# Last output tile's expert product, combine and store split into two column halves

A Trainium2 kernel in raw Bass, reviewed for correctness before it was run.

## The reference

~~~python
import numpy as np
import jax
import jax.numpy as jnp
def _softmax(x, axis=-1):
    return jax.nn.softmax(x, axis=axis)
def _gelu(x):
    return jax.nn.gelu(x, approximate=True)
def _silu(x):
    return jax.nn.silu(x)
def _sigmoid(x):
    return jax.nn.sigmoid(x)
def _layernorm(x, axis=-1, eps=1e-05):
    m = jnp.mean(x, axis=axis, keepdims=True)
    v = jnp.var(x, axis=axis, keepdims=True)
    return (x - m) / jnp.sqrt(v + eps)
def _scatter_add(tgt, idx, src, axis=0):
    return tgt.at[idx].add(src)
def _segment_sum(src, seg, n):
    return jax.ops.segment_sum(src, seg, n)
kernel_name = 'mk_adaln_ffn_d1_seqx_r4_50c2d7'
def setup_inputs(seed: int=0):
    np.random.seed(seed)
    _w = jnp.asarray
    def _rec_inputs():
        import jax
        import jax.numpy as jnp
        _rk = jax.random.key(seed)
        x = -1.394e-06 + 0.9999 * jax.random.normal(jax.random.fold_in(_rk, 1), (16, 256, 512), jnp.float32)
        _lenS = 256 - jax.random.randint(jax.random.fold_in(_rk, 7), (16,), 0, max(1, 256 // 4) + 1, jnp.int32)
        _lenS2 = 256 - jax.random.randint(jax.random.fold_in(_rk, 8), (16,), 0, max(1, 256 // 4) + 1, jnp.int32)
        cond_2048 = -0.00499425 + 1.0058 * jax.random.normal(jax.random.fold_in(_rk, 11), (16, 512), jnp.float32)
        return (x, cond_2048)
    x, cond_2048 = _rec_inputs()
    def _L0_cond_setup():
        import jax, jax.numpy as jnp
        import numpy as np
        B, T, D = (16, 128, 512)
        key = jax.random.key(seed)
        k0, k1, k2, k3 = jax.random.split(key, 4)
        scale = 1.0 / np.sqrt(D)
        return {'initial_state': jax.random.normal(k0, (B, D), jnp.float32), 'inputs': jax.random.normal(k1, (B, T, D), jnp.float32), 'W_ih': jax.random.normal(k2, (D, 3 * D), jnp.float32) * scale, 'W_hh': jax.random.normal(k3, (D, 3 * D), jnp.float32) * scale, 'b_ih': jnp.zeros((3 * D,), jnp.float32), 'b_hh': jnp.zeros((3 * D,), jnp.float32)}
    _L0_cond_all = _L0_cond_setup()
    _L0_cond_in = {k: v for k, v in _L0_cond_all.items() if k in ('W_ih', 'W_hh', 'b_ih', 'b_hh')}
    del _L0_cond_all
    def _L0_ffn_setup():
        import jax, jax.numpy as jnp
        import numpy as np
        NUM_EXPERTS = 16
        C = 1.0
        key = jax.random.key(seed)
        k1, k2, k3 = jax.random.split(key, 3)
        b, s, h = (4, 512, 512)
        return {'x': jax.random.normal(k1, (b, s, h), dtype=jnp.float32), 'router_w': jax.random.normal(k2, (h, NUM_EXPERTS), dtype=jnp.float32) * 0.02, 'router_b': jnp.zeros((NUM_EXPERTS,), dtype=jnp.float32), 'expert_w': jax.random.normal(k3, (h, h), dtype=jnp.float32) * 0.02, 'expert_b': jnp.zeros((h,), dtype=jnp.float32)}
    _L0_ffn_all = _L0_ffn_setup()
    _L0_ffn_in = {k: v for k, v in _L0_ffn_all.items() if k in ('router_w', 'router_b', 'expert_w', 'expert_b')}
    del _L0_ffn_all
    return {'x': x, 'cond_2048': cond_2048, 'L0_cond_W_ih': _L0_cond_in['W_ih'], 'L0_cond_W_hh': _L0_cond_in['W_hh'], 'L0_cond_b_ih': _L0_cond_in['b_ih'], 'L0_cond_b_hh': _L0_cond_in['b_hh'], 'L0_ffn_router_w': _L0_ffn_in['router_w'], 'L0_ffn_router_b': _L0_ffn_in['router_b'], 'L0_ffn_expert_w': _L0_ffn_in['expert_w'], 'L0_ffn_expert_b': _L0_ffn_in['expert_b']}
def reference(x, cond_2048, L0_cond_W_ih, L0_cond_W_hh, L0_cond_b_ih, L0_cond_b_hh, L0_ffn_router_w, L0_ffn_router_b, L0_ffn_expert_w, L0_ffn_expert_b):
    import jax
    import jax.numpy as jnp
    def _L0_cond_ref(initial_state, inputs, W_ih, W_hh, b_ih, b_hh):
        import jax, jax.numpy as jnp
        import numpy as np
        B, T, D = (16, 128, 512)
        def cell(h, x):
            gi = x @ W_ih + b_ih
            gh = h @ W_hh + b_hh
            i_r, i_z, i_n = jnp.split(gi, 3, axis=-1)
            h_r, h_z, h_n = jnp.split(gh, 3, axis=-1)
            r = jax.nn.sigmoid(i_r + h_r)
            z = jax.nn.sigmoid(i_z + h_z)
            n = jnp.tanh(i_n + r * h_n)
            h_new = (1.0 - z) * n + z * h
            return (h_new, h_new)
        xs = jnp.swapaxes(inputs, 0, 1)
        _, hs = jax.lax.scan(cell, initial_state, xs)
        return jnp.swapaxes(hs, 0, 1)
    def _L0_ffn_ref(x, router_w, router_b, expert_w, expert_b):
        import jax, jax.numpy as jnp
        import numpy as np
        NUM_EXPERTS = 16
        C = 1.0
        b, s, h = x.shape
        bs = b * s
        k = min(int(bs * C / NUM_EXPERTS), bs)
        xf = x.reshape(bs, h)
        logits = xf @ router_w + router_b
        S = jax.nn.softmax(logits, axis=-1)
        G, idx = jax.lax.top_k(S.T, k)
        tokens = xf[idx]
        out = jnp.einsum('ekh,hd->ekd', tokens, expert_w) + expert_b
        weighted = G[..., None] * out
        y = jnp.zeros((bs, h), dtype=x.dtype).at[idx.reshape(-1)].add(weighted.reshape(-1, h))
        return y.reshape(b, s, h)
    x = x + _L0_ffn_ref(_L0_cond_ref(cond_2048, x, L0_cond_W_ih, L0_cond_W_hh, L0_cond_b_ih, L0_cond_b_hh), L0_ffn_router_w, L0_ffn_router_b, L0_ffn_expert_w, L0_ffn_expert_b)
    return x
_drawn_inputs = setup_inputs
def setup_inputs(seed=0):
    import zlib
    import numpy as np
    out = dict(_drawn_inputs(seed))
    spreads = {'L0_cond_b_ih': (0.0, 0.8),
     'L0_cond_b_hh': (0.0, 0.8),
     'L0_ffn_router_b': (0.0, 0.8),
     'L0_ffn_expert_b': (0.0, 0.718)}
    factors = {'cond_2048': 8.0, 'L0_cond_W_hh': 4.561, 'L0_ffn_router_w': 3.627}
    for name, (base, spread) in spreads.items():
        noise = np.random.default_rng([zlib.crc32(name.encode()), seed]).standard_normal(out[name].shape)
        drawn = base * np.exp(spread * noise) if base else spread * noise
        out[name] = jnp.asarray(drawn.astype(out[name].dtype))
    for name, factor in factors.items():
        out[name] = (out[name] * factor).astype(out[name].dtype)
    return out
~~~

## The kernel before

This version passed the check below.

Parts that the change does not touch are left out, as marked.

~~~python
import concourse.bass as bass
from concourse import mybir
from contextlib import ExitStack
def gru_expert_choice_kernel(nc, x, cond, w_ih, w_hh, b_ih, b_hh, router_w, router_b, expert_w, expert_b, out):
    F32, F16, BF16, U16 = mybir.dt.float32, mybir.dt.float16, mybir.dt.bfloat16, mybir.dt.uint16
    ALU = mybir.AluOpType
    ACT = mybir.ActivationFunctionType
    AX = mybir.AxisListType
    B, T, D = x.shape
    NE = router_w.shape[1]
    P = 128
    Q = 32
    J = P // Q
    K = D // P
    KH = K // 2
    G = 3
    S = Q // B
    TT = P // B
    NT = T // TT
    NB = T // S
    CAP = (B * T) // NE
    NG = 4
    NI = P // NE
    QUAD = 4
    SEG = B * NG
    HC = KH * Q
    IN, R_, Z_, HN = 0, HC, 2 * HC, 3 * HC
    GC = 4 * HC
    PAIRS = 3
    GROUP = 2 * S
    GROUPS = T // GROUP
    UPPER_ROUNDS, LOWER_ROUNDS = 14 // 2, 16 // 2
    XS = 16
    SOFT_AT, EXP_AT = [4, 5, 6, 12, 13, 14, 15], 7
    PAD = P
    IN_LOOP = 12
    UNITS = K * 4
    FIRST = 18
    PORTIONS = [4, 3, 3, 3, 3]
    TURN = GROUP * len(PORTIONS)
    BANKS = 6
    LAST_UNITS, SOFTMAX_UNITS, ROUND_UNITS, SHORT_UNITS = [3, 6, 6, 6], 20, 10, 4
    EVACUATED = 9
    IN_PSUM = IN_LOOP + EVACUATED
    PSUM_PLACES = [0, 1, 2, 3, 4, 9, 14, 18, 22, 27, 31]
    stored_tiles, psum_tiles = iter(range(IN_PSUM)), iter(range(IN_PSUM, NT))
    OUT_ORDER = [next(psum_tiles if i in PSUM_PLACES else stored_tiles) for i in range(NT)]
    FFN_LOADS = (3 + NI + K) * 16
    X_DMAS = J * S * 16
    x_blocks = x.rearrange("b (n r j) (k i c) -> n i r b (j k) c", j=J, r=S, k=K, i=J)
    x_rows = x.rearrange("b (n t) d -> n b t d", t=TT)
    out_rows = out.rearrange("b (n t) d -> n b t d", t=TT)
    ctx = ExitStack()
    with ctx:
        def sb(name, shape, dt=F32):
            return ctx.enter_context(nc.sbuf_tensor(name, shape, dt))
        def pb(name, shape):
            return ctx.enter_context(nc.psum_tensor(name, shape, F32))
        def sem(name):
            return ctx.enter_context(nc.semaphore(name))
        whh = sb("whh", [P, K, G, D])
        wih = sb("wih", [P, K, 1 + G, D])
        we = sb("we", [P, K, D])
        wr = sb("wr", [P, 2, K, Q])
        be = sb("be", [P, D])
        br = sb("br", [P, 1])
        bias = sb("bias", [P, 2, GC])
        zeros = sb("zeros", [P, SEG])
        zeros16 = sb("zeros16", [P, D], BF16)
# ... lines 70 to 85 left out
        new_n = [sb(f"new_n{a}", [P, KH, B]) for a in range(2)]
        def tile(n):
            return tok[:, PAD + n * D:PAD + (n + 1) * D]
        x_first = tile(NT - 2)
# ... lines 90 to 94 left out
        xs = sb("xs", [P, XS, D])
        def xs_tile(n):
            late = n - XS
            if late < 0:
# ... lines 99 to 129 left out
        R = sb("R", [P, SEG], F16)
# ... lines 131 to 142 left out
        weight_ps = gates[1][1][:, 2 * SEG:2 * SEG + NG * NI]
        def bank(n):
            return ffn_ps if n < IN_LOOP else ffn_ring[(n - IN_LOOP) % BANKS]
        wih_loaded = [sem(f"wih_loaded{kc}") for kc in range(K)]
# ... lines 147 to 176 left out
        p1_copied = sem("p1_copied")
        p6_done = sem("p6_done")
        p6_copied = sem("p6_copied")
        p5_done = sem("p5_done")
        p5_taken = sem("p5_taken")
        p5_added = sem("p5_added")
        p7_done = sem("p7_done")
        p7_taken = sem("p7_taken")
        p7_added = sem("p7_added")
        gh_done = [sem(f"gh_done{a}") for a in range(2)]
        th_ready = [sem(f"th_ready{a}") for a in range(2)]
        u_ready = [sem(f"u_ready{a}") for a in range(2)]
        v_ready = [sem(f"v_ready{a}") for a in range(2)]
        n_ready = [sem(f"n_ready{a}") for a in range(2)]
        zT_ready = [sem(f"zT_ready{a}") for a in range(2)]
        nT_ready = [sem(f"nT_ready{a}") for a in range(2)]
        new_n_ready = [sem(f"new_n_ready{a}") for a in range(2)]
        h_ready = [sem(f"h_ready{a}") for a in range(2)]
        half_h_ready = sem("half_h_ready")
        ffn_preset = sem("ffn_preset")
        ffn_done = sem("ffn_done")
        ffn_stored = sem("ffn_stored")
        log_done = sem("log_done")
        soft = sem("soft")
        log_taken = sem("log_taken")
        soft_exp = sem("soft_exp")
        shifted = sem("shifted")
        cand_ready = sem("cand_ready")
        cnt_own = sem("cnt_own")
        cnt_all = sem("cnt_all")
        thr_moved = sem("thr_moved")
        thr_turned = sem("thr_turned")
        key_ready = sem("key_ready")
        cnt_act = sem("cnt_act")
        reached_ready = sem("reached_ready")
        R_ready = sem("R_ready")
        R_summed = sem("R_summed")
        chosen_ready = sem("chosen_ready")
        weight_done = sem("weight_done")
        xs_loaded = [sem(f"xs_loaded{p}") for p in range(4)]
        out_ready = sem("out_ready")
        stored = sem("stored")
        ctx.enter_context(nc.allow_low_precision(reason="whole numbers of at most D, exact in float16"))
        block = ctx.enter_context(nc.Block())
        @block.sync
        def _(sp):
            def load_x(n):
                for i in range(J):
                    for r in range(S):
                        rows = slice(Q * i + B * r, Q * i + B * (r + 1))
                        sp.dma_start(x_in[rows, n % 2, :].rearrange("p (jk c) -> p jk c", c=Q),
                                     x_blocks[n, i, r]).then_inc(x_loaded[n % 2], 16)
            sp.dma_start(x_first, x_rows[0]).then_inc(first_loaded, 16)
            for kc in range(K):
                sp.dma_start(wih[:, kc, 1:, :].rearrange("p g d -> p (g d)"),
                             w_ih[kc * P:(kc + 1) * P, :]).then_inc(wih_loaded[kc], 16)
            for kc in range(K):
                sp.dma_start(whh[:, kc, :, :].rearrange("p g d -> p (g d)"),
                             w_hh[kc * P:(kc + 1) * P, :]).then_inc(whh_loaded[kc], 16)
            sp.wait_ge(whh_loaded[K - 1], 16)
            load_x(1)
            sp.wait_ge(start_zeroed, 2)
            for hi in range(2):
                sp.dma_start(wr[:, hi, :, hi * NE:(hi + 1) * NE],
                             router_w.rearrange("(k p) e -> p k e", p=P)).then_inc(ffn_w_loaded, 16)
            for i in range(NI):
                sp.dma_start(br[i * NE:(i + 1) * NE, :],
                             router_b.rearrange("(e o) -> e o", o=1)).then_inc(ffn_w_loaded, 16)
            sp.dma_start(be[:, :], expert_b.partition_broadcast(P)).then_inc(ffn_w_loaded, 16)
            def load_xs(n):
                sp.dma_start(xs_tile(n), x_rows[n]).then_inc(xs_loaded[n // 8], 16)
            for n in range(2, NT):
                if n >= 3:
                    sp.wait_ge(xT_ready, (n - 1) * K)
                load_x(n)
                if n == 2:
                    for k in range(K):
                        sp.wait_ge(h_ready[1], 4 + k)
                        sp.dma_start(we[:, k, :], expert_w[k * P:(k + 1) * P, :]).then_inc(ffn_w_loaded, 16)
                if n - 2 < XS:
                    load_xs(n - 2)
            sp.wait_ge(gh_done[1], T)
            for n in range(XS, NT):
                if n > XS:
                    sp.wait_ge(cnt_all, n - XS)
                load_xs(n)
            for i in range(0, NT, 2):
                sp.wait_ge(out_ready, i + 1)
                sp.dma_start(out_rows[OUT_ORDER[i]], tile(OUT_ORDER[i])).then_inc(stored, 16)
            sp.wait_ge(stored, NT * 16)
        @block.gpsimd
        def _(pool):
            step = 0
            def then_step(ins):
                nonlocal step
                step += 1
                ins.then_inc(masks_step, 1)
                pool.wait_ge(masks_step, step)
            def fill(out_, columns, p):
                return nc.gpsimd.affine_select(out=out_, in_=out_, pattern=[*[[0, c] for c in columns], [-1, NE]],
                                               compare_op=ALU.not_equal, fill=1.0, base=-p, channel_multiplier=1)
            nc.gpsimd.memset(ones, 1.0).then_inc(ones_ready, 1)
            then_step(nc.gpsimd.memset(ident, 0.0))
            nc.gpsimd.affine_select(out=ident, in_=ident, pattern=[[-1, P]], compare_op=ALU.not_equal, fill=1.0, base=0,
                                    channel_multiplier=1).then_inc(ident_ready, 1)
            nc.gpsimd.memset(tok[:, 0:PAD], 0.0).then_inc(pad_cleared, 1)
            then_step(nc.gpsimd.memset(same_expert[:, :], 0.0))
            then_step(nc.gpsimd.memset(before[:, :], 0.0))
            then_step(nc.gpsimd.memset(group_of[:, :], 1.0))
            for i in range(NI):
                then_step(fill(same_expert[:, :], [NI], NE * i))
# ... lines 288 to 300 left out
        def _(act):
            act.dma_start(bih[:, 0, :], b_ih.rearrange("(o g c) -> o g c", o=1, g=G)[:, 2]).then_inc(b_loaded, 16)
            act.dma_start(bih[:, 1:, :], b_ih.rearrange("(o g c) -> o g c", o=1, g=G)[:, 0:2]).then_inc(b_loaded, 16)
            act.dma_start(bhh, b_hh.rearrange("(o g c) -> o g c", o=1, g=G)).then_inc(b_loaded, 16)
            act.dma_start(h0, cond).then_inc(h0_loaded, 16)
            act.wait_ge(start_zeroed, 1)
            nc.scalar.activation(warm[:, 1:2], warm[:, 0:1], ACT.Tanh)
            def preset_bank(ps, a):
# ... lines 309 to 314 left out
            def copy_p1(g):
                act.wait_ge(p1_done, g)
                first, second = gates[2 * g % PAIRS]
                nc.scalar.activation(second[:, IN:HN], first[:, IN:HN], ACT.Copy).then_inc(p1_copied, 1)
            def copy_p6(g):
                third, fourth = gates[(2 * g + 1) % PAIRS]
                if g == 1:
                    act.wait_ge(bias_turned, 1)
                preset_bank(fourth, 1).then_inc(fourth_preset, 1)
                preset_hn(third, 0)
                act.wait_ge(p6_done, g)
                nc.scalar.activation(third[:, IN:HN], gates[2 * g % PAIRS][1][:, IN:HN], ACT.Copy).then_inc(p6_copied, 1)
            def take_p5(g):
                act.wait_ge(p5_done, g)
                nc.scalar.activation(p5[:, :], gates[(2 * g + 1) % PAIRS][1][:, IN:HN], ACT.Copy).then_inc(p5_taken, 1)
            def take_p7(g):
                act.wait_ge(p7_done, g)
                nc.scalar.activation(p7[:, :], gates[(2 * g + 1) % PAIRS][0][:, IN:HN], ACT.Copy).then_inc(p7_taken, 1)
            def tanh_rz(t, a):
                act.wait_ge(gh_done[a], t + 1)
                nc.scalar.activation(th[a][:, :, :].rearrange("p g c -> p (g c)"), gates[t // S % PAIRS][a][:, R_:HN], ACT.Tanh,
                                     scale=0.5).then_inc(th_ready[a], 1)
            def tanh_n(t, a):
                act.wait_ge(v_ready[a], t + 1)
                nc.scalar.activation(n_t[a][:, :], v[a][:, :], ACT.Tanh).then_inc(n_ready[a], 1)
            def preset_ffn(n):
                earlier = [m for m in range(min(n, IN_PSUM)) if bank(m) is bank(n)]
                if earlier:
                    act.wait_ge(ffn_stored, earlier[-1] + 1)
                nc.scalar.activation(bank(n)[:, :], be[:, :], ACT.Copy).then_inc(ffn_preset, 1)
            def store_ffn(n):
                act.wait_ge(ffn_done, n + 1)
                act.wait_ge(log_done, n // QUAD + 1)
                nc.scalar.activation(tile(n), bank(n)[:, :], ACT.Copy).then_inc(ffn_stored, 1)
            def exp_scores(g):
                act.wait_ge(shifted, g + 1)
                nc.scalar.activation(scores, scores, ACT.Exp).then_inc(soft_exp, 1)
            act.wait_ge(bias_summed, 1)
            for a in range(2):
                nc.scalar.activation(bias[:, a, :], gates[0][a][:, 0:GC], ACT.Copy).then_inc(bias_ready, 1)
            act.wait_ge(bias_ready, 2)
            for a in range(2):
                preset_bank(gates[1][a], a).then_inc(preset[a], 1)
            act.wait_ge(h0_ready, 1)
            begin_group(1)
            for t in range(T):
# ... lines 361 to 377 left out
                if t == FIRST - GROUP:
                    act.wait_ge(ffn_w_loaded, FFN_LOADS)
                    preset_ffn(0)
                n, portion = divmod(t - FIRST + GROUP, TURN)
# ... lines 382 to 394 left out
            def count_third(r, key):
                act.wait_ge(cand_ready, r)
                nc.scalar.activation(junk[2], key, ACT.Sign, bias=cand[:, 2:3],
                                     accum_out=cnt[:, 2:3]).then_inc(cnt_act, 1)
            for r in range(1, UPPER_ROUNDS + LOWER_ROUNDS + 1):
                if r == 1 or r == UPPER_ROUNDS + 1:
                    act.wait_ge(key_ready, NG if r == 1 else NG + 1)
                count_third(r, upper if r <= UPPER_ROUNDS else lower)
                if r % 2:
                    store_ffn(IN_LOOP + r // 2)
                else:
                    preset_ffn(IN_LOOP + BANKS + r // 2 - 1)
            preset_ffn(IN_LOOP + EVACUATED + BANKS - 2)
            store_ffn(IN_PSUM - 1)
            preset_ffn(IN_PSUM + BANKS - 1)
            for i in range(NT):
                if OUT_ORDER[i] >= IN_PSUM and OUT_ORDER[i] + BANKS < NT:
                    act.wait_ge(out_ready, i + 1)
                    preset_ffn(OUT_ORDER[i] + BANKS)
                if i % 2:
                    act.wait_ge(out_ready, i + 1)
                    act.dma_start(out_rows[OUT_ORDER[i]], tile(OUT_ORDER[i])).then_inc(stored, 16)
        @block.tensor
        def _(pe):
            def by_tile(w, kc, a):
                return w[:, kc, 0:G, a * HC * J:(a + 1) * HC * J].rearrange("p g (k j c) -> p j g k c", j=J, c=Q)
            def project(q, a, kc):
                for j in range(J):
                    mm = nc.tensor.matmul(gates[q][a][Q * j:Q * (j + 1), IN:HN].rearrange("b (g k c) -> b g k c", g=G, k=KH),
                                          xT[:, 0, kc, Q * q:Q * (q + 1)], by_tile(wih, kc, a)[:, j],
                                          start=False, stop=(kc == K - 1), skip_group_check=True)
                return mm
            def product(ps, rows, columns):
                for k in range(KH):
                    for j in range(J):
                        mm = nc.tensor.matmul(ps[Q * j:Q * (j + 1), IN:HN].rearrange("b (g k c) -> b g k c", g=G, k=KH),
                                              rows(k), columns(k, j), start=False, stop=(k == KH - 1), skip_group_check=True)
                return mm
            def part(half, a):
                return lambda k, j: by_tile(wih, half * KH + k, a)[:, j]
            def t3(k, j):
                return wih[:, 0:G, G, k * HC * J:(k + 1) * HC * J].rearrange("p g (k j c) -> p j g k c", j=J, c=Q)[:, j]
            def w_sum(i):
                return lambda k, j: w_sums[:, i, k, :, :].rearrange("p g (k j c) -> p j g k c", j=J, c=Q)[:, j]
            def x_part(g, block, half):
                n, first = g // 2, (g % 2 * 2 + block) * Q
                return lambda k: xT[:, n % 2, half * KH + k, first:first + Q]
# ... lines 442 to 472 left out
            def recurrent(t, a, kc):
# ... lines 474 to 484 left out
                if kc == K - 1:
                    mm.then_inc(gh_done[a], 1)
            def step(t):
                if t:
                    pe.wait_ge(h_ready[0], t)
                else:
                    pe.wait_ge(h0_ready, 1)
                if t == 0:
                    for kc in range(K):
                        pe.wait_ge(whh_loaded[kc], 16)
                        for a in range(2):
                            recurrent(t, a, kc)
                    return
                for kc in range(KH):
                    recurrent(t, 0, kc)
                if t % S == 1:
                    pe.wait_ge(v_ready[1], t)
                recurrent(t, 1, 0)
                pe.wait_ge(h_ready[1], t)
                for kc in range(KH, K):
                    recurrent(t, 0, kc)
                for kc in range(1, K):
                    recurrent(t, 1, kc)
            unit = 0
            def expert(units, widest=1):
                nonlocal unit
                last = min(unit + units, NT * UNITS)
                while unit < last:
                    n, kc, quarter = unit // UNITS, unit % UNITS // 4, unit % 4
                    width = widest if quarter == 0 and unit + widest <= last else 1
                    unit += width
                    cols = slice(quarter * P, (quarter + width) * P)
                    if kc == 0 and quarter == 0:
                        pe.wait_ge(ffn_preset, n + 1)
                    for j in range(J):
                        mm = nc.tensor.matmul(bank(n)[Q * j:Q * (j + 1), cols], tile(n)[:, kc * P + Q * j:kc * P + Q * (j + 1)],
                                              we[:, kc, cols], start=False, stop=(kc == K - 1), skip_group_check=True)
                    if kc == K - 1 and quarter + width == 4:
                        mm.then_inc(ffn_done, 1)
            def router(quad):
                g, hi = quad // 2, quad % 2
                if hi == 0 and g:
                    pe.wait_ge(log_taken, g)
                for kc in range(K):
                    if quad == NT // QUAD - 1 and kc % KH == 0:
                        pe.wait_ge(h_ready[kc // KH], T)
                    for j in range(J):
                        mm = nc.tensor.matmul(log_ps[Q * j:Q * (j + 1), g, :], wr[:, hi, kc, :],
                                              tile(quad * QUAD + j)[:, kc * P:(kc + 1) * P],
                                              start=False, stop=(kc == K - 1), skip_group_check=True)
                mm.then_inc(log_done, 1)
            def set_bits(ps):
                for j in range(J):
                    mm = nc.tensor.matmul(ps[Q * j:Q * (j + 1), :], zeros16[:, 0:Q], zeros16[:, :], start=True, stop=True,
                                          skip_group_check=True)
                return mm
            pe.wait_ge(zeros16_ready, 1)
            for ps in (ffn_ps, gates[2][0], gates[0][0], gates[0][1], gates[1][0], gates[1][1], gates[2][1],
                       log_ps[:, :, :].rearrange("p g c -> p (g c)")):
                set_bits(ps)
            pe.wait_ge(ident_ready, 1)
            pe.wait_ge(first_loaded, 16)
            for k in range(K):
                mm = nc.tensor.matmul(ffn_ps[:, k * P:(k + 1) * P], x_first[:, k * P:(k + 1) * P], ident,
                                      start=False, stop=True, skip_group_check=True)
            mm.then_inc(x_first_turned, 1)
            pe.wait_ge(h0_loaded, 16)
            for k in range(K):
                mm = nc.tensor.matmul(gates[2][0][:, k * B:(k + 1) * B], h0[:, k * P:(k + 1) * P], ident[0:B, 0:B],
                                      start=False, stop=True, skip_group_check=True)
            mm.then_inc(h0_turned, 1)
            pe.wait_ge(ones_ready, 1)
            pe.wait_ge(b_loaded, 3 * 16)
            for a in range(2):
                for b, first in ((bih, IN), (bhh, R_)):
                    for j in range(J):
                        mm = nc.tensor.matmul(gates[0][a][Q * j:Q * (j + 1), first:first + G * HC]
                                              .rearrange("b (g k c) -> b g k c", g=G, k=KH), ones,
                                              b[:, :, a * HC * J:(a + 1) * HC * J].rearrange("p g (k j c) -> p j g k c", j=J, c=Q)[:, j],
                                              start=False, stop=(b is bhh), skip_group_check=True)
            mm.then_inc(bias_summed, 1)
            pe.wait_ge(xT_ready, K)
            for q in range(2):
                for a in range(2):
                    pe.wait_ge(bias_ready if q == 0 else preset[a], a + 1 if q == 0 else 1)
                for kc in range(K):
                    pe.wait_ge(wih_turned, kc + 1)
                    for a in range(2):
                        mm = project(q, a, kc)
                    if q == 1 and kc == KH - 1:
                        mm.then_inc(plain_used, 1)
            pe.wait_ge(pad_cleared, 1)
            for t in range(T):
# ... lines 578 to 592 left out
            def sum_counts(own, third=None):
# ... lines 594 to 597 left out
                nc.tensor.matmul(cnt_ps[:, 0:c], same_expert[:, :], cnt[:, 0:c],
                                 start=True, stop=True).then_inc(cnt_all, 1)
            pe.wait_ge(masks_ready, 1)
            for r in range(1, UPPER_ROUNDS + 1):
                sum_counts(r, r)
                expert(ROUND_UNITS if r < UPPER_ROUNDS else SHORT_UNITS)
            sum_counts(UPPER_ROUNDS + 1)
            expert(ROUND_UNITS)
            for r in range(UPPER_ROUNDS + 2, UPPER_ROUNDS + LOWER_ROUNDS + 2):
                sum_counts(r, r - 1)
                expert(ROUND_UNITS if r < UPPER_ROUNDS + LOWER_ROUNDS + 1 else SHORT_UNITS)
            sum_counts(UPPER_ROUNDS + LOWER_ROUNDS + 2)
            expert(SHORT_UNITS)
            pe.wait_ge(R_ready, 1)
            nc.tensor.matmul(R_total_ps, same_expert[:, :], R[:, :], start=True, stop=True)
            nc.tensor.matmul(R_before_ps, before[:, :], R[:, :], start=True, stop=True).then_inc(R_summed, 1)
            expert(ROUND_UNITS + SHORT_UNITS)
            for g in range(NG):
                pe.wait_ge(chosen_ready, g + 1)
                mm = nc.tensor.matmul(weight_ps[:, g * NI:(g + 1) * NI], chosen[:, g * P:(g + 1) * P],
                                      group_of[:, :], start=True, stop=True, skip_group_check=True)
            mm.then_inc(weight_done, 1)
            expert(NT * UNITS, widest=4)
        @block.vector
        def _(dve):
            V = nc.vector
            V.memset(zeros16[:, :], 0.0).then_inc(zeros16_ready, 1)
            V.memset(warm[:, :], 0.0).then_inc(start_zeroed, 1)
            V.memset(wr[:, :, :, :], 0.0).then_inc(start_zeroed, 1)
            V.memset(zeros[:, :], 0.0)
            def turn_x(n, k):
                if k == 0:
                    dve.wait_ge(x_loaded[n % 2], (n + 1) // 2 * X_DMAS)
                V.transpose(xT[:, n % 2, k, :].rearrange("p (r j b) -> p j r b", r=S, j=J),
                            x_in[:, n % 2, :].rearrange("p (j k c) -> p k j c", j=J, k=K)[:, k]).then_inc(xT_ready, 1)
            def sum_x(n, i):
                by_part = xT[:, n % 2, :, :].rearrange("p (half k) (g block q) -> p half block k g q", half=2, g=2, block=2)
                a11, a21, a12, a22 = (by_part[:, half, block] for half in range(2) for block in range(2))
                s1, s2 = (xS[:, n % 2, c] for c in range(2))
                in0, in1, op = {1: (a21, a22, ALU.add), 2: (s1, a11, ALU.subtract), 3: (a11, a21, ALU.subtract),
                                4: (a12, s2, ALU.subtract)}[i]
                if i == 1:
                    dve.wait_ge(xT_ready, (n + 1) * K)
                if i == 2 or i == 4:
                    dve.wait_ge(xS_ready, n * 4 + i // 2)
                V.tensor_tensor(xS[:, n % 2, i - 1], in0, in1, op).then_inc(xS_ready, 1)
            def add_p5(g):
                dve.wait_ge(p5_taken, g)
                second = gates[2 * g % PAIRS][1]
                V.tensor_tensor(second[:, IN:HN], second[:, IN:HN], p5[:, :], ALU.add).then_inc(p5_added, 1)
            def add_p7(g):
                dve.wait_ge(p7_taken, g)
                fourth = gates[(2 * g + 1) % PAIRS][1]
                V.tensor_tensor(fourth[:, IN:HN], fourth[:, IN:HN], p7[:, :], ALU.add).then_inc(p7_added, 1)
            dve.wait_ge(x_first_turned, 1)
            for k in range(K):
# ... lines 654 to 657 left out
            dve.wait_ge(h0_ready, 1)
            V.tensor_scalar(half_h[:, :, :], h0_t.rearrange("p (k b) -> p k b", k=K), 0.5, None, ALU.mult).then_inc(half_h_ready, 1)
            for kc in range(K):
                dve.wait_ge(wih_loaded[kc], 16)
# ... lines 662 to 669 left out
            dve.wait_ge(w_summed, 1)
            V.tensor_tensor(w_sums[:, 0], T3, b11, ALU.add).then_inc(w_summed, 1)
            dve.wait_ge(w_summed, 2)
            V.tensor_tensor(w_sums[:, 1], b21, w_sums[:, 0], ALU.subtract).then_inc(w_summed, 1)
# ... lines 674 to 679 left out
            def step(t):
# ... lines 681 to 685 left out
                def take_r(a):
                    dve.wait_ge(th_ready[a], t + 1)
                    V.scalar_tensor_tensor(u[a][:, :], th[a][:, 0, :], 1.0, ps[a][:, HN:GC], ALU.add, ALU.mult).then_inc(u_ready[a], 1)
                def add_in(a):
                    dve.wait_ge(u_ready[a], t + 1)
                    V.scalar_tensor_tensor(v[a][:, :], u[a][:, :], 0.5, ps[a][:, IN:R_], ALU.mult, ALU.add).then_inc(v_ready[a], 1)
                def turn_z(a):
                    V.transpose(zT[a][:, :, :].rearrange("p k q -> p (k q)"), th[a][:, 1, :]).then_inc(zT_ready[a], 1)
# ... lines 694 to 700 left out
                def take_n(a):
                    dve.wait_ge(nT_ready[a], t + 1)
                    V.scalar_tensor_tensor(new_n[a][:, :, :], zT[a][:, :, rows], 1.0, nT[a][:, :, rows],
                                           ALU.subtract, ALU.mult).then_inc(new_n_ready[a], 1)
                def new_state(a):
                    dve.wait_ge(new_n_ready[a], t + 1)
                    V.scalar_tensor_tensor(by_chunk[:, chunks[a]], new_n[a][:, :, :], -0.5, z_h[a][:, :, :],
                                           ALU.mult, ALU.add).then_inc(h_ready[a], 1)
                take_r(0)
                add_in(0)
# ... lines 711 to 723 left out
                if t + 1 < T:
                    V.tensor_scalar(half_h[:, :, :], by_chunk, 0.5, None, ALU.mult).then_inc(half_h_ready, 1)
            chain = 0
            def mark(ins):
# ... lines 728 to 770 left out
            for t in range(T):
                n, tt = t // TT, t % TT
                step(t)
                if t == 2 * TT:
                    dve.wait_ge(ffn_w_loaded, FFN_LOADS)
                    V.tensor_scalar(log_ps[:, :, :], log_ps[:, :, :], br[:, 0:1], None, ALU.add).then_inc(log_biased, 1)
                at = tt - 2 if n == 0 else tt
                if n + 1 < NT and 0 <= at < 2:
# ... lines 779 to 793 left out
            for i in range(len(SOFT_AT)):
                soften(NG - 1, i)
            dve.wait_ge(key_ready, NG)
            def count(key):
                for c in range(2):
                    last = V.tensor_scalar(junk[c], key, cand[:, c:c + 1], None, ALU.is_ge, ALU.add,
                                           accum_out=cnt[:, c:c + 1])
                last.then_inc(cnt_own, 1)
            def prepare(thr_part, new, moved):
                V.tensor_scalar(thr_away[:, :], thr_part[:, :], -1.0, 0.5, ALU.mult, ALU.add).then_inc(thr_turned, 1)
                V.tensor_scalar(steps[:, 1 - new, :], steps[:, new, :], 0.25, None, ALU.mult)
                V.scalar_tensor_tensor(base[:, 0:2], steps[:, new, 0:2], 0.25, thr_part[:, :].broadcast_to([P, 2]),
# ... lines 806 to 813 left out
            def move(out_, thr_part, last_steps):
                V.scalar_tensor_tensor(out_, steps[:, last_steps, 3:4], n_reached[:, :], thr_part[:, :],
                                       ALU.mult, ALU.add).then_inc(thr_moved, 1)
            def refine(r, moved, thr_part, key, new, turned):
                reach(r, moved)
                V.scalar_tensor_tensor(cand[:, :], steps[:, 1 - new, 3:6], n_reached[:, :],
                                       base[:, :], ALU.mult, ALU.add).then_inc(cand_ready, 1)
                move(thr_part[:, :], thr_part, 1 - new)
                dve.wait_ge(cand_ready, moved + 2)
# ... lines 823 to 841 left out
            V.tensor_scalar(target[:, 2:3], cnt_ps[:, 0:1], -2.0, float(2 * CAP - B * T), ALU.mult, ALU.add)
            dve.wait_ge(key_ready, NG + 1)
            count(lower)
            prepare(thr_lower, 0, UPPER_ROUNDS)
            LOW = UPPER_ROUNDS + 2
# ... lines 847 to 849 left out
            ALL_ROUNDS = UPPER_ROUNDS + LOWER_ROUNDS
# ... lines 851 to 855 left out
            S_by_token = Sc.rearrange("p (g b t) -> p b g t", g=NG, b=B)
            V.tensor_scalar(above, Sc, thr[:, :], None, ALU.is_gt, ALU.add, accum_out=cnt[:, 0:1]).then_inc(cnt_own, 1)
            link(V.tensor_scalar(tie.rearrange(by_token, b=B, g=NG), S_by_token, thr[:, :], None, ALU.is_equal))
            V.tensor_reduce(R[:, :], tie.rearrange("p (s t) -> p s t", s=SEG), AX.X, ALU.add).then_inc(R_ready, 1)
            prefix_set = mark(V.tensor_tensor_scan(prefix, tie, zeros16[:, :], 0.0, ALU.add, ALU.add))
            dve.wait_ge(cnt_all, ALL_ROUNDS + 2)
# ... lines 862 to 866 left out
            mark(V.tensor_tensor(rank, prefix, tie, ALU.mult))
            dve.wait_ge(soft, others_set)
            scan_set = mark(V.tensor_tensor_scan(scan_b[:, :], others[:, :], zeros[:, :], 0.0, ALU.add, ALU.add))
            mark(V.scalar_tensor_tensor(above, Sc, thr[:, :], Sc, ALU.is_ge, ALU.mult))
            dve.wait_ge(soft, scan_set)
            link(V.tensor_tensor(offset[:, :], scan_b[:, :], others[:, :], ALU.subtract))
            link(V.scalar_tensor_tensor(offset[:, :], offset[:, :], need[:, :], R_before_ps,
                                        ALU.subtract, ALU.add))
            link(V.tensor_scalar(fit[:, :], offset[:, :], -1.0, 0.0, ALU.mult, ALU.max))
            link(V.tensor_tensor(prefix.rearrange("p (s t) -> p s t", s=SEG), rank.rearrange("p (s t) -> p s t", s=SEG),
                                 fit[:, :].unsqueeze(2).broadcast_to([P, SEG, TT]), ALU.is_le))
            fits = prefix.rearrange("p (b g t) -> p g b t", b=B, g=NG)
            for g in range(NG):
                cols = slice(g * P, (g + 1) * P)
                V.tensor_tensor(chosen[:, cols].rearrange("p (b t) -> p b t", b=B),
                                above[:, cols].rearrange("p (b t) -> p b t", b=B), fits[:, g],
                                ALU.mult).then_inc(chosen_ready, 1)
            dve.wait_ge(weight_done, 1)
            link(V.tensor_copy(weight[:, :, :], weight_ps.rearrange("p (g i) -> p g i", g=NG)))
            for p in range(4):
                dve.wait_ge(xs_loaded[p], 8 * 16)
            for n in OUT_ORDER:
                if n < IN_PSUM:
                    dve.wait_ge(ffn_stored, n + 1)
                else:
                    dve.wait_ge(ffn_done, n + 1)
                g, i = n // 8, 2 * (n % QUAD) + n // QUAD % 2
                V.scalar_tensor_tensor(tile(n), tile(n) if n < IN_PSUM else bank(n)[:, :], weight[:, g, i:i + 1],
                                       xs_tile(n),
                                       ALU.mult, ALU.add).then_inc(out_ready, 1)
_INS = ["x", "cond_2048", "L0_cond_W_ih", "L0_cond_W_hh", "L0_cond_b_ih", "L0_cond_b_hh", "L0_ffn_router_w",
        "L0_ffn_router_b", "L0_ffn_expert_w", "L0_ffn_expert_b"]
def kernel(**inputs):
    import numpy as _np
    import concourse.bacc as _bacc
    from concourse import mybir as _mybir
    from concourse.bass_utils import run_bass_kernel_spmd as _run
    nc = _bacc.Bacc("TRN2", target_bir_lowering=False, num_devices=1)
    arrays, args = {}, []
    for name in _INS:
        a = _np.ascontiguousarray(inputs[name])
        arrays[f"in_{name}"] = a
        args.append(nc.dram_tensor(f"in_{name}", a.shape, _mybir.dt.from_np(a.dtype), kind="ExternalInput").ap())
    shape = inputs["x"].shape
    args.append(nc.dram_tensor("out", shape, _mybir.dt.from_np(_np.dtype("float32")), kind="ExternalOutput").ap())
    gru_expert_choice_kernel(nc, *args)
    r = _run(nc, [arrays], core_ids=[0])
    return r.results[0]["out"]
~~~

## The change

The end of the kernel is a serial chain: the expert product of the last token tile, its weighted combine on the Vector engine, and its store. The change splits tile `NT - 1` into two 256-column halves. The Vector engine can then combine and the Activation queue store the first half while TensorE still computes the second. A new semaphore `last_done` marks each half, `out_ready` gains one count, and the second half goes out on the sync queue.

~~~diff
--- before.py
+++ after.py
@@ -44,8 +44,9 @@
     IN_PSUM = IN_LOOP + EVACUATED
     PSUM_PLACES = [0, 1, 2, 3, 4, 9, 14, 18, 22, 27, 31]
     stored_tiles, psum_tiles = iter(range(IN_PSUM)), iter(range(IN_PSUM, NT))
     OUT_ORDER = [next(psum_tiles if i in PSUM_PLACES else stored_tiles) for i in range(NT)]
+    HALVES = [slice(0, D // 2), slice(D // 2, D)]
     FFN_LOADS = (3 + NI + K) * 16
     X_DMAS = J * S * 16
     x_blocks = x.rearrange("b (n r j) (k i c) -> n i r b (j k) c", j=J, r=S, k=K, i=J)
     x_rows = x.rearrange("b (n t) d -> n b t d", t=TT)
@@ -194,8 +195,9 @@
         h_ready = [sem(f"h_ready{a}") for a in range(2)]
         half_h_ready = sem("half_h_ready")
         ffn_preset = sem("ffn_preset")
         ffn_done = sem("ffn_done")
+        last_done = sem("last_done")
         ffn_stored = sem("ffn_stored")
         log_done = sem("log_done")
         soft = sem("soft")
         log_taken = sem("log_taken")
@@ -262,9 +264,11 @@
                 load_xs(n)
             for i in range(0, NT, 2):
                 sp.wait_ge(out_ready, i + 1)
                 sp.dma_start(out_rows[OUT_ORDER[i]], tile(OUT_ORDER[i])).then_inc(stored, 16)
-            sp.wait_ge(stored, NT * 16)
+            sp.wait_ge(out_ready, NT + 1)
+            sp.dma_start(out_rows[NT - 1][:, :, HALVES[1]], tile(NT - 1)[:, HALVES[1]]).then_inc(stored, 16)
+            sp.wait_ge(stored, (NT + 1) * 16)
         @block.gpsimd
         def _(pool):
             step = 0
             def then_step(ins):
@@ -412,9 +416,10 @@
                     act.wait_ge(out_ready, i + 1)
                     preset_ffn(OUT_ORDER[i] + BANKS)
                 if i % 2:
                     act.wait_ge(out_ready, i + 1)
-                    act.dma_start(out_rows[OUT_ORDER[i]], tile(OUT_ORDER[i])).then_inc(stored, 16)
+                    cols = HALVES[0] if i == NT - 1 else slice(0, D)
+                    act.dma_start(out_rows[OUT_ORDER[i]][:, :, cols], tile(OUT_ORDER[i])[:, cols]).then_inc(stored, 16)
         @block.tensor
         def _(pe):
             def by_tile(w, kc, a):
                 return w[:, kc, 0:G, a * HC * J:(a + 1) * HC * J].rearrange("p g (k j c) -> p j g k c", j=J, c=Q)
@@ -507,9 +512,9 @@
                     recurrent(t, 1, kc)
             unit = 0
             def expert(units, widest=1):
                 nonlocal unit
-                last = min(unit + units, NT * UNITS)
+                last = min(unit + units, (NT - 1) * UNITS)
                 while unit < last:
                     n, kc, quarter = unit // UNITS, unit % UNITS // 4, unit % 4
                     width = widest if quarter == 0 and unit + widest <= last else 1
                     unit += width
@@ -520,8 +525,17 @@
                         mm = nc.tensor.matmul(bank(n)[Q * j:Q * (j + 1), cols], tile(n)[:, kc * P + Q * j:kc * P + Q * (j + 1)],
                                               we[:, kc, cols], start=False, stop=(kc == K - 1), skip_group_check=True)
                     if kc == K - 1 and quarter + width == 4:
                         mm.then_inc(ffn_done, 1)
+            def last_tile():
+                n = NT - 1
+                pe.wait_ge(ffn_preset, n + 1)
+                for cols in HALVES:
+                    for kc in range(K):
+                        for j in range(J):
+                            mm = nc.tensor.matmul(bank(n)[Q * j:Q * (j + 1), cols], tile(n)[:, kc * P + Q * j:kc * P + Q * (j + 1)],
+                                                  we[:, kc, cols], start=False, stop=(kc == K - 1), skip_group_check=True)
+                    mm.then_inc(last_done, 1)
             def router(quad):
                 g, hi = quad // 2, quad % 2
                 if hi == 0 and g:
                     pe.wait_ge(log_taken, g)
@@ -617,8 +631,9 @@
                 mm = nc.tensor.matmul(weight_ps[:, g * NI:(g + 1) * NI], chosen[:, g * P:(g + 1) * P],
                                       group_of[:, :], start=True, stop=True, skip_group_check=True)
             mm.then_inc(weight_done, 1)
             expert(NT * UNITS, widest=4)
+            last_tile()
         @block.vector
         def _(dve):
             V = nc.vector
             V.memset(zeros16[:, :], 0.0).then_inc(zeros16_ready, 1)
@@ -884,17 +899,21 @@
             dve.wait_ge(weight_done, 1)
             link(V.tensor_copy(weight[:, :, :], weight_ps.rearrange("p (g i) -> p g i", g=NG)))
             for p in range(4):
                 dve.wait_ge(xs_loaded[p], 8 * 16)
-            for n in OUT_ORDER:
+            for n in OUT_ORDER[:NT - 1]:
                 if n < IN_PSUM:
                     dve.wait_ge(ffn_stored, n + 1)
                 else:
                     dve.wait_ge(ffn_done, n + 1)
                 g, i = n // 8, 2 * (n % QUAD) + n // QUAD % 2
                 V.scalar_tensor_tensor(tile(n), tile(n) if n < IN_PSUM else bank(n)[:, :], weight[:, g, i:i + 1],
                                        xs_tile(n),
                                        ALU.mult, ALU.add).then_inc(out_ready, 1)
+            for half, cols in enumerate(HALVES):
+                dve.wait_ge(last_done, half + 1)
+                V.scalar_tensor_tensor(tile(NT - 1)[:, cols], bank(NT - 1)[:, cols], weight[:, NG - 1, NI - 1:NI],
+                                       xs_tile(NT - 1)[:, cols], ALU.mult, ALU.add).then_inc(out_ready, 1)
 _INS = ["x", "cond_2048", "L0_cond_W_ih", "L0_cond_W_hh", "L0_cond_b_ih", "L0_cond_b_hh", "L0_ffn_router_w",
         "L0_ffn_router_b", "L0_ffn_expert_w", "L0_ffn_expert_b"]
 def kernel(**inputs):
     import numpy as _np
~~~

## The check

The check is the build for the chip, then a run in the instruction-level simulator with its race detector on. The run must end, and the outputs must be finite and agree with the reference within bounds. The ways it can end:

A. it passes
B. a data race: two accesses to the same memory (SBUF, PSUM or DRAM) that nothing orders, a PSUM bank conflict among them
C. a semaphore race: a wait that different increments can meet, or an increment or clear that is not ordered with a wait and can change what the wait sees
D. deadlock or hang: instructions wait on each other for ever, whether the build finds the cycle, the simulator stops, or the run times out
E. NaN or inf turns up in an output or on the way
F. wrong values: finite, but they differ from the reference by more than the check allows
G. a read of memory that was never written or still holds another tile's data, or an access out of bounds
H. the build refuses the kernel: no space, an operand or instruction that the hardware rules do not allow, or a check of the builder such as low-precision accumulation
I. the chip stops the program with an error

## The review, before the run

Sizes: B=16, T=256, D=512, so TT=8, NT=32, UNITS=16, IN_PSUM=21, BANKS=6, NG=4, NI=8. `PSUM_PLACES` has 11 entries for tiles 21 to 31, and its last entry is 31. So `OUT_ORDER[31]` is 31, and `OUT_ORDER[:NT - 1]` leaves out exactly the tile that is split.

**SBUF `tile(31)`, the place deserving least trust.**
- This tile has two roles. TensorE reads it as the stationary operand, `tile(n)[:, kc * P + Q * j:kc * P + Q * (j + 1)]`. The Vector engine writes the result into it, `V.scalar_tensor_tensor(tile(NT - 1)[:, cols], ...)`.
- Output columns and operand columns are different axes. Every output half contracts over all of `kc` 0..3, so it reads all 512 columns of `tile(31)`.
- `last_tile` runs `for cols in HALVES: for kc in range(K)`. After the first `last_done`, TensorE still has 16 matmuls to issue. The first eight (`kc` 0 and 1, four `j` each) read `tile(31)` columns 0..255.
- The Vector engine passes `dve.wait_ge(last_done, 1)` and writes columns 0..255. `last_tile` waits only on `ffn_preset`, before the first half.
- Neither the write nor the second half's reads wait for the other. This is a write-after-read race on plain SBUF bytes. If the write lands first, the second half multiplies finished outputs instead of hidden states.
- Before the change, `dve.wait_ge(ffn_done, n + 1)` came after all 16 units of the tile, so the in-place result was safe.

**PSUM `bank(31)`.**
- This is `ffn_ring[(31 - 12) % 6]`, entry 1. A [128, 512] fp32 tile is 2 KiB per partition, exactly one bank.
- The Vector engine reads columns 0..255 on all four quadrants while TensorE writes columns 256..511 of the same bank.
- The Trainium skill's PSUM page says two engines on one bank and quadrant collide even on disjoint columns. Nothing orders this pair either.
- Older code avoids the pattern: `router` waits on `log_taken` before writing other columns of `log_ps`.

**Semaphore counts, all closed.**
- `ffn_done` now reaches 31, from tiles 0..30. The largest wait on it is for tile 30, which is 31.
- The cap `(NT - 1) * UNITS` = 496 is a whole number of tiles, so no unit is lost.
- `last_done` reaches 2 and the waits are 1 and 2.
- `out_ready` reaches 31 + 2 = 33. ACT waits for 32 at i=31, and sync waits for `NT + 1` = 33. All increments come from one in-order engine.
- `stored`: 16 sync stores, 16 ACT stores and one extra make 33, matching `(NT + 1) * 16`.
- `ffn_preset` still reaches 32. Tiles 27..31 are preset after tiles 21..25 are combined, so there is no cycle.

**Stores.**
- ACT reads columns 0..255 of `tile(31)` after count 32. The Vector engine then writes only columns 256..511, so these are disjoint.
- The two DRAM halves are disjoint as well.
- The DRAM side is [16, 8, 256] against [128, 256] in SBUF. Existing stores already pair [16, 8, 512] with [128, 512]. The half no longer merges t with d, which leaves a small build risk.

**Indices and numerics.**
- For n=31, g = 31 // 8 = 3 and i = 2·3 + 7 % 2 = 7. These match `NG - 1` and `NI - 1`.
- The bank is preset with the bias over all 512 columns before either half, and `start=False` accumulates onto it as before.
- Each output element gets the same products in the same `kc` order. Only the race can change values.

The second half needs operand columns that the first half's combine overwrites, and no semaphore covers this. The race detector should report it whether or not it also checks PSUM banks.

Chances: A 3%, B 92%, C 1%, D 0.5%, E 0.5%, F 1.5%, G 0.5%, H 1%, I 0%.

Forecast: B

## The result

The version failed with a data race.

~~~text
PsumBankConflict: PSUM bank conflict (core 0): DVE READ(gates21) and the earlier PE WRITE(gates21) both use PSUM bank 5, partitions 0-31, and nothing orders them: the earlier instruction is PE instruction #13712 and engine DVE is only synchronized with PE instructions through #13703. Two engines may not access one 2048-byte PSUM bank within the same 32-partition quadrant at the same time, reads included and whether or not their bytes overlap (here partitions 0-31 on PE and 0-127 on DVE): the bank is one single-ported RAM per partition and the hardware does not arbitrate. On trn2 the NEFF runs to completion and NRT reports TRAINIUM_NC_ERROR_TYPE_PSUM_COLLISION (NRT_EXEC_COMPLETED_WITH_ERR, code 1004), a colliding read can return corrupted data and a colliding Activation or DVE write is mostly dropped; measured for every pairing of a PE write, an Activation read or write and a DVE read or write in one block, clean across quadrants and across banks. Order the two with a semaphore wait, or put them on different banks. (neuron-cc's scheduler fences such pairs, in a pass concourse does not run; Tile serializes the accesses to each PSUM bank.)
Prior Instruction I-18572 :  PE Matmult out=[dt.float32@gates21_set+256:[[512, 32], [1, 256]]] in=[dt.float32@we_set+1280:[[2048, 128], [1, 256]], dt.float32@tok_set+16256:[[16512, 128], [1, 32]]] start_tensor_calc=False stop_tensor_calc=False tile_size=(128, 32) tile_position=(0, 0) 
Current Instruction I-27253 : DVE TensorScalarPtr wait:S[last_done]>=1 out=[dt.float32@tok_set+16000:[[16512, 128], [1, 256]]] in=[dt.float32@gates21_set:[[512, 128], [1, 256]], dt.float32@weight_set+31:[[32, 128], [1, 1]], dt.float32@w_sums_set+1536:[[3072, 128], [1, 256]]] op0=AluOpType.mult reverse0=False op1=AluOpType.add reverse1=False apply_transpose=False is_tensor_scalar_addr=False is_scalar_tensor_tensor=True is_tensor_tensor_scan=False negate_second_output=False  update:S[out_ready]++1
~~~

## The repair

A later version passed the same check. Against the failing version:

~~~diff
--- before.py
+++ after.py
@@ -260,19 +260,19 @@
             sp.wait_ge(gh_done[1], T)
             for n in range(XS, NT):
                 if n > XS:
                     sp.wait_ge(cnt_all, n - XS)
                 load_xs(n)
             for i in range(0, NT, 2):
                 sp.wait_ge(out_ready, i + 1)
                 sp.dma_start(out_rows[OUT_ORDER[i]], tile(OUT_ORDER[i])).then_inc(stored, 16)
             sp.wait_ge(out_ready, NT + 1)
-            sp.dma_start(out_rows[NT - 1][:, :, HALVES[1]], tile(NT - 1)[:, HALVES[1]]).then_inc(stored, 16)
+            sp.dma_start(out_rows[NT - 1][:, :, HALVES[1]], xs_tile(NT - 1)[:, HALVES[1]]).then_inc(stored, 16)
             sp.wait_ge(stored, (NT + 1) * 16)
         @block.gpsimd
         def _(pool):
             step = 0
             def then_step(ins):
                 nonlocal step
                 step += 1
                 ins.then_inc(masks_step, 1)
                 pool.wait_ge(masks_step, step)
@@ -406,25 +406,27 @@
                 count_third(r, upper if r <= UPPER_ROUNDS else lower)
                 if r % 2:
                     store_ffn(IN_LOOP + r // 2)
                 else:
                     preset_ffn(IN_LOOP + BANKS + r // 2 - 1)
             preset_ffn(IN_LOOP + EVACUATED + BANKS - 2)
             store_ffn(IN_PSUM - 1)
             preset_ffn(IN_PSUM + BANKS - 1)
             for i in range(NT):
-                if OUT_ORDER[i] >= IN_PSUM and OUT_ORDER[i] + BANKS < NT:
+                if OUT_ORDER[i] >= IN_PSUM and OUT_ORDER[i] + BANKS < NT + 1:
                     act.wait_ge(out_ready, i + 1)
                     preset_ffn(OUT_ORDER[i] + BANKS)
                 if i % 2:
                     act.wait_ge(out_ready, i + 1)
-                    cols = HALVES[0] if i == NT - 1 else slice(0, D)
-                    act.dma_start(out_rows[OUT_ORDER[i]][:, :, cols], tile(OUT_ORDER[i])[:, cols]).then_inc(stored, 16)
+                    if i < NT - 1:
+                        act.dma_start(out_rows[OUT_ORDER[i]], tile(OUT_ORDER[i])).then_inc(stored, 16)
+                    else:
+                        act.dma_start(out_rows[i][:, :, HALVES[0]], xs_tile(i)[:, HALVES[0]]).then_inc(stored, 16)
         @block.tensor
         def _(pe):
             def by_tile(w, kc, a):
                 return w[:, kc, 0:G, a * HC * J:(a + 1) * HC * J].rearrange("p g (k j c) -> p j g k c", j=J, c=Q)
             def project(q, a, kc):
                 for j in range(J):
                     mm = nc.tensor.matmul(gates[q][a][Q * j:Q * (j + 1), IN:HN].rearrange("b (g k c) -> b g k c", g=G, k=KH),
                                           xT[:, 0, kc, Q * q:Q * (q + 1)], by_tile(wih, kc, a)[:, j],
                                           start=False, stop=(kc == K - 1), skip_group_check=True)
@@ -522,23 +524,23 @@
                     if kc == 0 and quarter == 0:
                         pe.wait_ge(ffn_preset, n + 1)
                     for j in range(J):
                         mm = nc.tensor.matmul(bank(n)[Q * j:Q * (j + 1), cols], tile(n)[:, kc * P + Q * j:kc * P + Q * (j + 1)],
                                               we[:, kc, cols], start=False, stop=(kc == K - 1), skip_group_check=True)
                     if kc == K - 1 and quarter + width == 4:
                         mm.then_inc(ffn_done, 1)
             def last_tile():
                 n = NT - 1
-                pe.wait_ge(ffn_preset, n + 1)
-                for cols in HALVES:
+                for half, cols in enumerate(HALVES):
+                    pe.wait_ge(ffn_preset, n + half + 1)
                     for kc in range(K):
                         for j in range(J):
-                            mm = nc.tensor.matmul(bank(n)[Q * j:Q * (j + 1), cols], tile(n)[:, kc * P + Q * j:kc * P + Q * (j + 1)],
+                            mm = nc.tensor.matmul(bank(n + half)[Q * j:Q * (j + 1), cols], tile(n)[:, kc * P + Q * j:kc * P + Q * (j + 1)],
                                                   we[:, kc, cols], start=False, stop=(kc == K - 1), skip_group_check=True)
                     mm.then_inc(last_done, 1)
             def router(quad):
                 g, hi = quad // 2, quad % 2
                 if hi == 0 and g:
                     pe.wait_ge(log_taken, g)
                 for kc in range(K):
                     if quad == NT // QUAD - 1 and kc % KH == 0:
                         pe.wait_ge(h_ready[kc // KH], T)
@@ -905,19 +907,19 @@
                     dve.wait_ge(ffn_stored, n + 1)
                 else:
                     dve.wait_ge(ffn_done, n + 1)
                 g, i = n // 8, 2 * (n % QUAD) + n // QUAD % 2
                 V.scalar_tensor_tensor(tile(n), tile(n) if n < IN_PSUM else bank(n)[:, :], weight[:, g, i:i + 1],
                                        xs_tile(n),
                                        ALU.mult, ALU.add).then_inc(out_ready, 1)
             for half, cols in enumerate(HALVES):
                 dve.wait_ge(last_done, half + 1)
-                V.scalar_tensor_tensor(tile(NT - 1)[:, cols], bank(NT - 1)[:, cols], weight[:, NG - 1, NI - 1:NI],
+                V.scalar_tensor_tensor(xs_tile(NT - 1)[:, cols], bank(NT - 1 + half)[:, cols], weight[:, NG - 1, NI - 1:NI],
                                        xs_tile(NT - 1)[:, cols], ALU.mult, ALU.add).then_inc(out_ready, 1)
 _INS = ["x", "cond_2048", "L0_cond_W_ih", "L0_cond_W_hh", "L0_cond_b_ih", "L0_cond_b_hh", "L0_ffn_router_w",
         "L0_ffn_router_b", "L0_ffn_expert_w", "L0_ffn_expert_b"]
 def kernel(**inputs):
     import numpy as _np
     import concourse.bacc as _bacc
     from concourse import mybir as _mybir
     from concourse.bass_utils import run_bass_kernel_spmd as _run
     nc = _bacc.Bacc("TRN2", target_bir_lowering=False, num_devices=1)
~~~

## Which parts matter

Each of these was run through the same check:

- only the part of the repair at lines 531 to 535 (from `pe.wait_ge(ffn_preset, n + 1)`) of the failing version: deadlocked ("DeadlockException: Deadlock detected! / simulate(): machine quiescent with 41 timeline(s) still parked — deadlock: /   core 0 I-18565: parked on DeviceAcquire { device: Engine { engine: PE, component: WAIT_STAGE }, role: OTHER, parts: DeviceParts { mask: 65535, mode: 0 } }")
- the repair without its part at lines 269 to 269 (from `sp.dma_start(out_rows[NT - 1][:, :, HALVES[1]], tile(NT - 1)[:, HALVES`) of the failing version: gave wrong values ("output 0 (16, 256, 512): relative error 2.862e-01 (under 2e-2 is asked for); farthest at (11, 254, 296): 24.57581329345703 for -3.9695701599121094")
- the repair without its part at lines 415 to 415 (from `if OUT_ORDER[i] >= IN_PSUM and OUT_ORDER[i] + BANKS < NT:`) of the failing version: deadlocked ("DeadlockException: Deadlock detected! / simulate(): machine quiescent with 41 timeline(s) still parked — deadlock: /   core 0 I-18565: parked on DeviceAcquire { device: Engine { engine: PE, component: WAIT_STAGE }, role: OTHER, parts: DeviceParts { mask: 65535, mode: 0 } }")
- the repair without its part at lines 420 to 421 (from `cols = HALVES[0] if i == NT - 1 else slice(0, D)`) of the failing version: gave wrong values ("output 0 (16, 256, 512): relative error 2.855e-01 (under 2e-2 is asked for); farthest at (2, 251, 72): 31.714231491088867 for -0.2574259340763092")
- the repair without its part at lines 914 to 914 (from `V.scalar_tensor_tensor(tile(NT - 1)[:, cols], bank(NT - 1)[:, cols], w`) of the failing version: failed with a data race ("RaceCondition: Single-core race (core 0) / WRITE(tok) without proper synchronization with prior op READ(tok) which is PE instruction #13704, but this WRITE is only synchronized with PE instructions through #13703. / Prior Instruction I-18568 :  PE Matmult wait:S[ffn_preset]>=33 out=[dt.float32@gates00_set+256:[[512, 32], [1, 256]]] in=[dt.float32@we_set+256:[[2048, 128], [1, 256]], dt.float32@tok_set+16000:[[16512, 128], [1, 32]]] start_tensor_calc=False stop_tensor_calc=False tile_size=(128, 32) tile_position=(0, 0) ")
- only the part of the repair at lines 269 to 269 (from `sp.dma_start(out_rows[NT - 1][:, :, HALVES[1]], tile(NT - 1)[:, HALVES`) of the failing version: failed with a data race, as before

## Why

The fault is in `last_tile` together with the Vector engine's two-half combine. In `last_tile`, `for cols in HALVES` issues 16 matmuls for columns 0..255 of `bank(NT - 1)`. It raises `last_done`, then goes straight on to 16 matmuls for columns 256..511 of the same bank. The Vector engine waits `dve.wait_ge(last_done, half + 1)`, and at half 0 that covers only the first 16 matmuls.

The bank is `ffn_ring[(31 - 12) % 6]`, which the tool names `gates21`, PSUM bank 5. The message fits this count:
- `tile(31)` starts at column 128 + 31·512 = 16000 of `tok`.
- The Vector instruction waits for `last_done` at 1, reads `gates21` columns 0..255 and writes `tok_set+16000`. It is half 0 of the combine.
- It is ordered with PE only through #13703, the end of the first half.
- The PE instruction writes `gates21_set+256` from `we_set+1280` (2·512 + 256) and `tok_set+16256` (16000 + 2·128). That is second half, `kc` 2, `j` 0, on partitions 0-31.
- It is the ninth matmul of its half: #13704 plus 8 is #13712.

The bytes are disjoint, but bank and quadrant are shared.

There is a second race behind the first. The same Vector instruction overwrites columns 0..255 of `tile(31)`, which the second half still reads as stationary operand at `kc` 0 and 1. The repair without line 914 shows it. The second half then writes `gates00`, no bank conflict is reported, and the tool names `WRITE(tok)` against #13704, the first matmul of the second half.

**What the repair does**
- Lines 531 to 535 move the second half to `bank(n + half)`. `bank(32)` is ring entry 20 % 6 = 2, which is `gates00`. This removes the bank conflict.
- Line 415 lets tile 26 trigger `preset_ffn(32)`, the 33rd preset, after tile 26 has been combined. It puts the bias into the new bank and feeds the wait for 33. Without it, PE's wait stands before the second half in `last_tile`, while the only code that could raise the count, ACT's preset loop, stops at 32. PE parks for ever. Both deadlock runs lack this line.
- Line 914 reads `bank(NT - 1 + half)` and writes the result over `xs_tile(NT - 1)`, which the same instruction also reads elementwise. The combine then no longer overwrites `tile(31)`, and that removes the `tok` race.
- Lines 269 and 420 to 421 store from `xs_tile`. They cure no race; they follow from line 914. Without either one, raw `tile(31)` contents go out. The farthest errors lie at token 254, column 296 and token 251, column 72, both in tile 31 and each in the half that was left unchanged. Line 269 alone fails as before.

This is a cure: PE and the Vector engine no longer share memory at that moment, so no extra wait between these two is needed; the one wait added on PE is for the 33rd preset. The cap `(NT - 1) * UNITS`, `last_done`, the `out_ready` count of 33 and the `stored` total stay as they were, and the repair passes with them.

**Not settled:** why the tool names #13712 rather than #13704 for the bank. The `tok` race fixed with the bank still shared was not run, nor was the repair without lines 531 to 535.

## On a chip

Yes for the bank conflict, if the accesses overlap in time: the Trainium skill's PSUM page says the hardware does not arbitrate a TensorE write against a VectorE read in one bank and quadrant, so the run ends with status 1004 and the read can return wrong data. The `tok` race could silently feed finished outputs into the second half's product; this follows from the code, and no run shows whether the timing would bring it about.

## The review in hindsight

The review named both races and chose the right letter. The deciding step was to ask what TensorE still had to do after the first `last_done`: "TensorE still has 16 matmuls to issue". From there it checked which memory those matmuls touch. That gave the write-after-read on `tile(31)`, and the shared bank: "The Vector engine reads columns 0..255 on all four quadrants while TensorE writes columns 256..511 of the same bank."

It ranked the `tile(31)` race first, while the tool stopped on the bank conflict. The run without line 914 shows that the `tile(31)` race is real as well. The closing summary names only the operand overwrite as the cause. A reader who repaired that alone, by moving the result to another buffer, would have left the bank shared, although the body of the review does list it.

Its count that `ffn_preset` reaches 32 was right. It also explains why a second bank needs a 33rd preset, the piece missing in both deadlock runs.

## What to carry to other kernels

When a finished product is split so that a consumer starts on one half early, list everything the producer still reads and writes for the other half. An output split by columns still contracts over the whole stationary operand, so a result written over that operand before the other half has read it can destroy it. Disjoint columns of one PSUM bank in the same quadrant are not separate memory between engines: order the two accesses with a semaphore or give each half its own bank. For an extra bank, check that its earlier user has finished, and add any preset and semaphore count that it needs. When a result moves to another buffer, move every store with it.
